# A change to a kernel

A Trainium2 kernel in raw Bass. Each change is traced through the code before it is run; then its result is given, and at the end why.

## The inputs

From the reference program:

~~~python
kernel_name = 'mk_flamingo_gated_d1_seqx_r4_3ad7b4'
~~~

The reference program's inputs, by name, type and shape:

~~~text
x: float32 [32, 100, 256]
ctx_1024: float32 [32, 361, 256]
mask_BxSxS2_bf1: bool [32, 100, 361]
g_xattn: float32 [1]
g_ffn: float32 [1]
L0_xattn_Wq: float32 [256, 256]
L0_xattn_bq: float32 [256]
L0_xattn_Wk: float32 [256, 256]
L0_xattn_bk: float32 [256]
L0_xattn_Wv: float32 [256, 256]
L0_xattn_bv: float32 [256]
L0_xattn_Wo: float32 [256, 256]
L0_xattn_bo: float32 [256]
L0_ffn_q_w: float32 [1024, 256]
L0_ffn_k_w: float32 [1024, 256]
L0_ffn_v_w: float32 [64, 256, 128]
L0_ffn_o_w: float32 [64, 128, 256]
L0_ffn_sel_v_w: float32 [64, 256]
L0_ffn_sel_o_w: float32 [64, 256]
L0_ffn_route_scale: float32 [1]
~~~

## The kernel

This version passes the check below. Parts that the changes do not touch are left out, as marked.

~~~python
from contextlib import ExitStack
import concourse.bass as bass
from concourse import mybir
F32 = mybir.dt.float32
F16 = mybir.dt.float16
U8 = mybir.dt.uint8
I32 = mybir.dt.int32
ALU = mybir.AluOpType
ACT = mybir.ActivationFunctionType
AX = mybir.AxisListType.X
NB, SQ, SK, D = 32, 100, 361, 256
T = NB * SQ
P = 128
NT = T // P
DC = D // P
XH, XD = 16, 16
XG = P // XD
KC = 3
CLOSE = 4
HEAD = (0, 2, 4, 6, 1, 3, 5, 7, 8, 10, 12, 14, 9, 11, 13, 15)
# ... lines 21 to 23 left out
H, E, PD = 8, 8, 128
# ... lines 25 to 29 left out
NW = 400
NC = T // NW
def at_least(eng, sem, value):
    if not isinstance(value, int) or value > 0:
        eng.wait_ge(sem, value)
def pass_wait(eng, passed):
    eng.sem_inc(passed, 1)
class Batch:
    def __init__(self, n, par, half):
        self.n, self.par, self.half = n, par, half
    def next(self):
        return Batch(self.n + 1, 1 - self.par, self.half + self.par)
    def before(self):
        return Batch(self.n - 1, 1 - self.par, self.half - (1 - self.par))
def fixed(n):
    return Batch(n, n % 2, n // 2)
def batches(eng, body, tail=4):
# ... lines 47 to 53 left out
def is_first(b):
    return isinstance(b.n, int) and b.n == 0
def is_last(b):
    return isinstance(b.n, int) and b.n == NB - 1
# ... lines 58 to 67 left out
class Store:
# ... lines 69 to 72 left out
    def psum(self, name, shape):
        return self.ctx.enter_context(self.nc.psum_tensor(name, shape, F32))
# ... lines 75 to 110 left out
def stage_queries(nc, k, sems, cross, big, x, g_xattn, g_ffn, wq_t, bq, ctx_t, weights, biases, q_parts):
    with ExitStack() as ctx:
# ... lines 113 to 136 left out
        def tiles(g):
# ... lines 138 to 146 left out
        def sync(sp, between):
# ... lines 148 to 175 left out
            for g in range(4):
                between(g)
                cut = slice(g * T // 4, (g + 1) * T // 4)
                sp.wait_ge(s_hi, DC * NC // 4 * (g + 1))
                sp.dma_start(q_parts[0, :, cut].rearrange("(c p) t -> p c t", p=P),
                             qhi[:, :, cut]).then_inc(s_out[g], 16)
                sp.wait_ge(s_lo, DC * NC // 4 * (g + 1))
                sp.dma_start(q_parts[1, :, cut].rearrange("(c p) t -> p c t", p=P),
                             qlo[:, :, cut]).then_inc(s_out[g], 16)
        def gpsimd(pool):
# ... lines 186 to 190 left out
            pool.memset(cross.qst[:, :, :, :], 0.0).then_inc(s_zero, 1)
# ... lines 192 to 210 left out
        def vector(dve, between):
# ... lines 212 to 235 left out
            for n in range(DC * NC):
# ... lines 237 to 241 left out
        def scalar(act, between):
# ... lines 243 to 246 left out
            def copy_turned(t):
                act.wait_ge(s_t, t + 1)
                act.activation(xnt[:, :, t * P:(t + 1) * P],
                               pt[:, t % 2, 0:DC * P].rearrange("p (c n) -> p c n", c=DC),
                               ACT.Copy).then_inc(s_xnt, 1)
            root(0)
            for t in tiles(0):
# ... lines 254 to 273 left out
        def tensor(pe, between):
            def turn(t):
                pe.wait_ge(s_xn, t + 1)
                at_least(pe, s_xnt, t - 1)
# ... lines 278 to 282 left out
            for t in tiles(0):
                turn(t)
            for g in range(GROUPS):
# ... lines 286 to 288 left out
                for n in units(g):
                    c, w = n % DC, n // DC
                    at_least(pe, s_lo, n - 3)
# ... lines 292 to 301 left out
        programs.vector, programs.scalar, programs.tensor = vector, scalar, tensor
        programs.s_weights, programs.s_split, programs.s_tanh = s_cw, s_clo, s_tanh
        programs.s_zero, programs.s_stored = s_zero, s_out
        return programs
def stage_cross(nc, k, sems, queries, cross, f, x, ctx_t, mask, q_parts, k_parts, big, mv, x1, sel_t, q_t, k_t):
# ... lines 307 to 312 stand in the diff
        if lag <= i < XH + lag:
            work(b, i - lag)
        elif i < lag and not is_first(b):
            work(b.before(), i - lag + XH)
    with ExitStack() as ctx:
# ... lines 318 to 320 left out
        qst, vz, ex = cross.qst, cross.vz, cross.ex
        ones, bvb, tgbo, khi, klo = cross.ones, cross.bvb, cross.tgbo, cross.khi, cross.klo
        kst, mraw, mbias, xb, xbias = cross.kst, cross.mraw, cross.mbias, cross.xb, cross.xbias
        x1b = big[0:SQ, :].rearrange("p (b d) -> p b d", d=D)
        st, smv = m.sbuf("c_st", [SQ, 6]), m.sbuf("c_smv", [SQ, 2, 2])
        sm = m.sbuf("c_sm", [SQ, 4, SK])
        nmax = m.sbuf("c_nmax", [SQ, 4])
        ext = m.sbuf("c_ext", [KW, RING, KC * SQ])
        den = m.sbuf("c_den", [SQ, 2, XH])
        rden = m.sbuf("c_rden", [SQ, XH])
        rdx = m.sbuf("c_rdx", [SQ, XH, XD])
        rt = m.sbuf("c_rt", [P, DC * SQ])
        an = m.sbuf("c_an", [P, DC * SQ])
        anh, anl = (m.sbuf(f"c_an{n}", [P, DC * SQ], F16) for n in ("hi", "lo"))
# ... lines 335 to 343 stand in the diff
            held.sems(f"c_s_{n}", 2) for n in ("ctx", "kwh", "kwl", "kst", "qst", "mask", "x", "st"))
        s_k, s_khi, s_klo, s_v, s_vz, s_mb, s_xb = (
            held.sem(f"c_s_{n}") for n in ("k", "khi", "klo", "v", "vz", "mb", "xb"))
        s_s, s_sm, s_ex, s_t, s_extd, s_exta, s_pv = (
            held.sem(f"c_s_{n}") for n in ("s", "sm", "ex", "tr", "extd", "exta", "pv"))
# ... lines 349 to 352 left out
        def x1_at(b):
            return x1b[:, b.n, :] if leaves(b) else x1s[:, b.par, :]
# ... lines 355 to 358 left out
        s_rd, s_rdx, s_r, s_rt, s_an, s_o, s_x1 = (
            held.sem(f"c_s_{n}") for n in ("rd", "rdx", "r", "rt", "an", "o", "x1"))
        def wait_copy(eng, b, h):
            if h < 0:
                if is_first(b):
                    return
                b, h = b.before(), h + XH
# ... lines 366 to 368 left out
            else:
                eng.wait_ge(s_extd, (XH - len(ACT_COPIES)) * b.n + h + 1 - by_act)
        def sync_programs(sp):
            def load_ctx(b):
                at_least(sp, s_cl, b.n - 1)
# ... lines 374 to 376 left out
            def load_queries(b):
                at_least(sp, s_s, XH * (b.n - 1))
                for ab in range(2):
                    for r in range(4):
                        row = 64 * ab + XD * r
                        src = q_parts[r // 2, :, bass.ds(b.n * SQ, SQ)].rearrange(
                            "(j a d) q -> a d j q", a=2, d=XD)
                        sp.dma_start(qst[row:row + XD, b.par, ab::2, :], src[ab]).then_inc(s_qst[b.par], 16)
            def load_rest(b):
                at_least(sp, s_mb, b.n - 1)
                pass_wait(sp, s_pass_sp)
                sp.dma_start(mraw[:, b.par, :], mask[b.n, :, :]).then_inc(s_mask[b.par], 16)
                at_least(sp, s_xb, b.n - 1)
                sp.dma_start(xb[:, b.par, :], x[bass.ds(b.n * SQ, SQ), :]).then_inc(s_x[b.par], 16)
            def stack_keys(b):
                for part, done, src, landed in ((0, s_khi, khi, s_kwh), (1, s_klo, klo, s_kwl)):
                    sp.wait_ge(done, DC * (b.n + 1))
                    sp.dma_start(k_parts[b.par, :, part, :, :].rearrange("a p s -> p a s"),
                                 src[:, b.par, :, :]).then_inc(landed[b.par], 16)
                at_least(sp, s_s, XH * (b.n - 1))
                for landed in (s_kwh, s_kwl):
                    sp.wait_ge(landed[b.par], 16 * (b.half + 1))
                for ab in range(2):
                    src = k_parts[b.par, ab, :, :, :].rearrange("t (d j) s -> (t d) j s", d=XD)
                    for pair in range(2):
                        row = 64 * ab + 2 * XD * pair
                        sp.dma_start(kst[row:row + 2 * XD, b.par, :, :], src).then_inc(s_kst[b.par], 16)
            def store(b):
                sp.wait_ge(s_x1, b.n + 1)
                sp.dma_start(x1[bass.ds(b.n * SQ, SQ), :], x1_at(b)).then_inc(s_st[b.par], 16)
# ... lines 407 to 444 left out
            def rest():
# ... lines 446 to 451 left out
        def gpsimd(pool):
# ... lines 453 to 474 left out
            def spread(b):
# ... lines 476 to 478 left out
                pool.tensor_copy(rdx[:, :, :], rden[:, :].unsqueeze(2).broadcast_to([SQ, XH, XD])
                                 ).then_inc(s_rdx, 1)
            def normalize_pair(b):
# ... lines 482 to 484 left out
                for n in (b, b.next()):
# ... lines 486 to 488 left out
                for n in (b, b.next()):
# ... lines 490 to 492 left out
            PART = H * PD // PARTS
# ... lines 494 to 501 left out
            def split_router(n):
                w, part = divmod(n, PARTS)
                src = f.wst[:, w, :, part * PART:(part + 1) * PART]
                cut = slice(w * H * PD + part * PART, w * H * PD + (part + 1) * PART)
                pool.wait_ge(f.s_loaded[n // 2], 16)
                pool.tensor_scalar(f.qkhi[:, :, cut], src, WS, None, ALU.mult).then_inc(f.s_high, 1)
                pool.wait_ge(f.s_high, n + 2)
                pool.tensor_scalar(src, src, WS, None, ALU.mult).then_inc(f.s_scaled, 1)
                pool.wait_ge(f.s_scaled, n + 2)
                pool.tensor_tensor(f.qklo[:, :, cut], src, f.qkhi[:, :, cut],
                                   ALU.subtract).then_inc(f.s_low, 1)
            def body(b):
                if not is_first(b):
                    spread(b.before())
                bias_x(b)
                if has_three_before(b) and b.par:
                    normalize_pair(b.before().before().before())
# ... lines 519 to 528 left out
            widen_mask(fixed(0))
            pool.wait_ge(queries.s_weights, 48)
            pool.tensor_scalar(woh[:, :, :], wo[:, :, :], WS, None, ALU.mult).then_inc(s_woh, 1)
            split(fixed(2))
            pool.wait_ge(s_tg, 3)
            batches(pool, body, TAIL)
            spread(fixed(NB - 1))
        def vector_programs(dve):
# ... lines 537 to 543 left out
            def key_lo(b, c):
                dve.wait_ge(s_khi, DC * b.n + c + 1)
                at_least(dve, s_kwl[b.par], 16 * b.half)
                dve.scalar_tensor_tensor(out=klo[:, b.par, c, :], in0=p_p[:, c, 0:SK],
                                         scalar=bkc[:, c:c + 1], in1=khi[:, b.par, c, :],
                                         op0=ALU.add, op1=ALU.subtract).then_inc(s_klo, 1)
            def masked(b, h):
                if h == 0:
                    dve.wait_ge(s_mb, b.n + 1)
                dve.wait_ge(s_s, XH * b.n + h + 1)
# ... lines 554 to 560 stand in the diff
                if h in ACT_COPIES:
                    return
                dve.wait_ge(s_t, XH * b.n + h + 1)
                at_least(dve, s_pv, XH * b.n + h + 1 - RING)
                dve.tensor_copy(ext[:, h % RING, :], p_t[0:KW, h % 2, 0:KC * SQ]).then_inc(s_extd, 1)
            def invert(b):
                dve.wait_ge(s_ex, XH * (b.n + 1))
                at_least(dve, s_rdx, b.n)
                dve.reciprocal(rden[:, :], den[:, b.par, :]).then_inc(s_rd, 1)
            def normalize(b):
# ... lines 571 to 577 stand in the diff
            def residual(b):
                dve.wait_ge(s_o, b.n + 1)
                dve.wait_ge(s_xb, b.n + 1)
                if not leaves(b):
# ... lines 582 to 588 stand in the diff
                dve.wait_ge(s_x1, b.n + 1)
                at_least(dve, s_mv, b.n)
                pass_wait(dve, s_pass_dve)
                dve.bn_stats(st[:, :], x1_at(b)).then_inc(s_bn, 1)
            def mean_var(b):
                dve.wait_ge(s_bn, b.n + 1)
# ... lines 595 to 598 left out
            def start(n):
                if n in (0, 3):
                    for c in range(DC):
                        key_lo(fixed(n // 3), c)
                elif n == 4:
                    bias_values()
                elif n == 6:
# ... lines 606 to 611 left out
                    dve.tensor_scalar(tgbo[:, :], p_p[:, 0, 0:D], k.tanh_g[:, 0:1], None,
                                      ALU.mult).then_inc(s_tg, 1)
            def tail(b, step):
                if step == 0:
                    residual(b)
                if step == 1:
                    moments(b)
                if step == 2:
                    mean_var(b)
            def body(b):
                for i in range(XH):
                    lagging(b, i, LAG_C, copy_ext)
                    masked(b, i)
                    if i in (3, 5) and later(b, 2):
# ... lines 626 to 632 stand in the diff
                    if has_two_before(b):
                        tail(b.before().before(), i)
                    if is_last(b):
                        tail(b.before(), i - 13)
            def rest():
                dve.wait_ge(s_tg, 3)
                batches(dve, body)
                last = fixed(NB - 1)
                for i in range(XH, XH + LAG_C):
                    lagging(last, i, LAG_C, copy_ext)
                invert(last)
                normalize(last)
                attention_low(last)
                residual(last)
                moments(last)
                mean_var(last)
            return start, rest
        def scalar_programs(act):
            def key_hi(b, c):
                act.wait_ge(s_k, DC * b.n + c + 1)
                at_least(act, s_kwh[b.par], 16 * b.half)
                act.activation(khi[:, b.par, c, :], p_p[:, c, 0:SK], ACT.Identity,
                               bias=bkc[:, c:c + 1]).then_inc(s_khi, 1)
            def values(b, c):
                if c == 0:
                    at_least(act, s_pv, XH * (b.n - 1))
                act.wait_ge(s_v, KC * b.n + c + 1)
                rows = KW if c < KC - 1 else KL
                act.activation(vz[0:rows, b.par, c, :, 0:3:2, :],
                               p_p[0:rows, c % 2, 0:D].rearrange("p (j a d) -> p j a d", a=2, d=XD),
                               ACT.Copy, scale=1.0 / WS).then_inc(s_vz, 1)
            def exp(b, h):
                if h == 0:
                    at_least(act, s_rd, b.n - 1)
                act.wait_ge(s_sm, XH * b.n + h + 1)
                at_least(act, s_t, XH * b.n + h - 3)
                act.activation(ex[:, h % 4, 0:SK], sm[:, h % 4, :], ACT.Exp, scale=-1.0,
                               bias=nmax[:, h % 4:h % 4 + 1],
                               accum_out=den[:, b.par, HEAD[h]:HEAD[h] + 1]).then_inc(s_ex, 1)
            def attention_high(b):
                act.wait_ge(s_an, b.n + 1)
                act.activation(anh[:, :], an[:, :], ACT.Copy).then_inc(s_anh, 1)
# ... lines 675 to 681 stand in the diff
                        key_hi(fixed(n // 3), c)
                elif n == 1:
                    act.wait_ge(queries.s_zero, 2)
                    values(fixed(0), 0)
                    values(fixed(0), 1)
                elif n == 2:
                    values(fixed(0), 2)
            def copy_ext(b, h):
                if h not in ACT_COPIES:
                    return
                act.wait_ge(s_t, XH * b.n + h + 1)
                at_least(act, s_pv, XH * b.n + h + 1 - RING)
                act.activation(ext[:, h % RING, :], p_t[0:KW, h % 2, 0:KC * SQ], ACT.Copy
                               ).then_inc(s_exta, 1)
            def body(b):
                for i in range(XH):
# ... lines 698 to 700 left out
                    if i == 7 and not is_first(b):
                        copy_rt(b.before())
                    if i == 10 and not is_first(b):
                        attention_high(b.before())
                    if i in (8, 11, 14) and not is_last(b):
                        values(b.next(), (8, 11, 14).index(i))
                    exp(b, i)
            def rest():
                act.wait_ge(queries.s_zero, 3)
                batches(act, body)
                last = fixed(NB - 1)
                for i in range(XH, XH + LAG_E):
# ... lines 713 to 715 left out
                act.wait_ge(s_rt, NB)
                act.activation(warm[:, :], rt[:, 0:1], ACT.Sigmoid)
            return start, rest
        def tensor_programs(pe):
            def keys(b, c, kc):
                if kc == 0:
# ... lines 722 to 724 left out
                    at_least(pe, s_vz, KC * done - c)
                for i, (w, x) in enumerate(((whi, ctxh), (whi, ctxl), (wlo, ctxh))):
                    last = pe.matmul(p_p[:, c, 0:SK], w[:, 0, kc, c * P:(c + 1) * P],
# ... lines 728 to 731 left out
            def values(b, c, kc):
                if kc == 0:
                    if c == KC - 1:
                        pe.wait_ge(s_vz, KC * b.n + 1)
                    elif is_last(b):
                        pe.wait_ge(s_vz, KC * b.n)
                    else:
                        keyed = b.n if is_first(b) else b.n + 1
                        pe.wait_ge(s_klo, DC * keyed + c + 1)
                rows = KW if c < KC - 1 else KL
                for i, (x, w) in enumerate(((ctxh, whi), (ctxh, wlo), (ctxl, whi))):
                    last = pe.matmul(p_p[0:rows, c % 2, 0:D], x[:, b.par, kc, c * KW:c * KW + rows],
                                     w[:, 1, kc, :], start=kc == 0 and i == 0,
                                     stop=kc == DC - 1 and i == 2)
                if kc == DC - 1:
                    last.then_inc(s_v, 1)
            def scores(b, h):
# ... lines 749 to 756 stand in the diff
                wait_copy(pe, b, h - 2)
                for c in range(KC):
                    last = pe.transpose(p_t[0:KW, h % 2, c * SQ:(c + 1) * SQ],
                                        ex[:, h % 4, c * KW:(c + 1) * KW], k.ident[0:SQ, 0:SQ])
                last.then_inc(s_t, 1)
            def attend(b, h):
                if h % CLOSE != CLOSE - 1:
                    return
# ... lines 765 to 771 stand in the diff
                    if copied:
                        wait_copy(pe, b, copied[-1])
                for c in range(KC):
                    for n in range(first, h + 1):
# ... lines 776 to 782 stand in the diff
                        if c == KC - 1:
# ... lines 784 to 802 stand in the diff
                        keys(fixed(n // 3), m // DC, m % DC)
                elif n == 1:
                    for m in range(2 * DC):
                        values(fixed(0), m // DC, m % DC)
                elif n == 2:
                    for m in range(DC):
                        values(fixed(0), 2, m)
                elif n == 5:
                    pe.wait_ge(s_bvb, DC)
                    pe.wait_ge(s_klo, 2 * DC)
                    pe.wait_ge(queries.s_weights, 48)
                    for c in range(DC):
                        pe.matmul(p_p[:, 0, 0:D], bvb[:, c, :], wo[:, c, :], start=c == 0, stop=False)
                    pe.matmul(p_p[:, 0, 0:D], ones[0:1, :], bor[:, :], start=False,
                              stop=True).then_inc(s_bo, 1)
# ... lines 818 to 824 stand in the diff
                    if i in ahead and later(b, ahead[i][0]):
                        n, work, *args = ahead[i]
                        work(later(b, n), *args)
                    owed = behind_last if is_last(b) else behind
                    if i in owed and not is_first(b):
                        work, *args = owed[i]
                        work(b.before(), *args)
                    lagging(b, i, LAG_T, turn)
                    lagging(b, i, LAG_A, attend)
            def rest():
                pe.wait_ge(s_tg, 3)
                batches(pe, body)
                last = fixed(NB - 1)
                for i in range(XH, XH + LAG_A):
                    lagging(last, i, LAG_T, turn)
                    lagging(last, i, LAG_A, attend)
                turn_rden(last)
                for c in range(DC):
                    project(last, c)
            return start, rest
# ... lines 845 to 850 left out
def stage_attention_in(nc, queries, cross):
    with nc.Block() as block:
        @block.sync
        def _(sp):
            start, rest = cross.sync(sp)
            queries.sync(sp, start)
            rest()
# ... lines 858 to 862 left out
        def _(dve):
            start, rest = cross.vector(dve)
            queries.vector(dve, start)
            rest()
        @block.scalar
        def _(act):
            start, rest = cross.scalar(act)
            queries.scalar(act, start)
            rest()
        @block.tensor
        def _(pe):
            start, rest = cross.tensor(pe)
            queries.tensor(pe, start)
            rest()
def stage_experts_in(nc, k, sems, f, big, mv, v_t, rs, qk_out, v_out):
    with ExitStack() as ctx:
        m, held = Store(nc, ctx), Store(nc, sems)
        x1t = big[0:SQ, :].rearrange("p (b d) -> p b d", d=D)
# ... lines 881 to 884 left out
        m1, m2, top, tot = (m.sbuf(f"e_{n}", [P, NT * 2 * H]) for n in ("m1", "m2", "top", "tot"))
        order = m.sbuf("e_order", [P, E])
        rsb = m.sbuf("e_rs", [P, 1])
        VW = 2 * E * PD
# ... lines 889 to 896 left out
        rest = big[:, 2 * T:2 * T + 12 * PD].rearrange("p (a e d) -> p a e d", a=2, d=PD)
        tmp, tsum = rest[:, :, 0:4, :], rest[:, :, 4:6, :]
        tsum1 = m.sbuf("e_tsum1", [P, 2, PD])
        p_t = m.psum("e_pt", [P, 4, 512])
        p_v = m.psum("e_pv", [P, 2, 2, 512])
# ... lines 902 to 908 left out
        s_qk, s_qe, s_vhi, s_vlo, s_vp = (held.sem(f"e_s_{n}") for n in ("qk", "qe", "vhi", "vlo", "vp"))
# ... lines 910 to 919 left out
        QF = 4
        SPLIT = 9
        def sync(sp):
# ... lines 923 to 925 left out
            with sp.Fori(0, H) as i:
                for u in range(2):
                    sp.wait_ge(s_qe, QF + NC * (2 * i + u + 1))
# ... lines 929 to 994 left out
        def vector(dve):
# ... lines 996 to 1010 left out
            dve.wait_ge(s_p, NT)
# ... lines 1012 to 1075 left out
        def scalar(act):
            def probabilities(t):
                act.wait_ge(s_l, t + 1)
                act.activation(big[:, t * P:(t + 1) * P], p_q[:, (t - NT) % QF, 0:P], ACT.Sigmoid,
                               scale=1.0 / WS).then_inc(s_p, 1)
            for t in range(NB):
                bank, tok = turned(t)
                act.wait_ge(s_t, t + 1)
                act.activation(xhi[:, :, tok], bank, ACT.Copy).then_inc(s_xhi, 1)
# ... lines 1085 to 1088 left out
            act.sem_inc(s_qe, QF)
            with act.Fori(0, H) as i:
                for u in range(2):
                    act.wait_ge(s_qo[u], 16 * i + 16)
                    for c in range(NC):
                        act.wait_ge(s_qk, NC * (2 * i + u) + c + 1)
                        act.activation(qko[:, u, c * NW:(c + 1) * NW], p_q[:, c % QF, 0:NW],
                                       ACT.Copy).then_inc(s_qe, 1)
            act.sem_inc(s_av, 8)
            def unit(i, t, hh):
                n = 50 * i + 2 * t + hh
                act.wait_ge(s_vp, 2 * n + 2)
                act.wait_ge(s_ts, n + 1)
                for e in range(4):
                    gate = k.gates[:, bass.ds(t * P + 2 * E * i + E * hh + 4 + e, 1)]
                    act.activation(tmp[:, hh, e, :], p_v[:, hh, 1, e * PD:(e + 1) * PD], ACT.Copy,
                                   scale=gate).then_inc(s_av, 1)
            with act.Fori(0, H // 2 - 1) as i:
                with act.Fori(0, NT) as t:
# ... lines 1108 to 1113 left out
        def tensor(pe):
            def logits(t):
# ... lines 1116 to 1118 left out
                at_least(pe, s_p, t - QF + 1)
                tok = slice(t * P, (t + 1) * P)
                for n, (c, a, b) in enumerate((c, a, b) for c in range(DC)
                                              for a, b in ((xhi, shi), (xhi, slo), (xlo, shi))):
                    last = pe.matmul(p_q[:, (t - NT) % QF, 0:P], a[:, c, tok], b[:, c, :],
                                     start=n == 0, stop=n == 3 * DC - 1)
                last.then_inc(s_l, 1)
            for t in range(NB):
                if t >= NB - 2:
                    pe.wait_ge(s_xn, t - NB + 3)
                at_least(pe, s_xlo, t - 3)
# ... lines 1130 to 1137 left out
            def project(u):
                for w in range(NC):
                    if isinstance(u, int) and u == 0 and w < QF:
                        pe.wait_ge(s_p, NT - QF + w + 1)
                    else:
                        pe.wait_ge(s_qe, NC * u + w + 1)
                    tok = slice(w * NW, (w + 1) * NW)
                    for n, (c, a, b) in enumerate((c, a, b) for c in range(DC)
                                                  for a, b in ((qkhi, xhi), (qkhi, xlo), (qklo, xhi))):
                        last = pe.matmul(p_q[:, w % QF, 0:NW], a[:, c, bass.ds(u * PD, PD)],
                                         b[:, c, tok], start=n == 0, stop=n == 3 * DC - 1)
                    last.then_inc(s_qk, 1)
# ... lines 1150 to 1159 stand in the diff
                    else:
                        pe.wait_ge(s_av, 4 * n + 4)
                    col = 2 * DC * VW * i + E * PD * hh + half * 512
                    for j, (c, a, w) in enumerate((c, a, w) for c in range(DC)
                                                  for a, w in ((xhi, 0), (xhi, 1), (xlo, 0))):
                        last = pe.matmul(p_v[:, hh, half, :], a[:, c, bass.ds(t * P, P)],
                                         vw[:, bass.ds(col + (w * DC + c) * VW, 512)],
                                         start=j == 0, stop=j == 3 * DC - 1)
                    last.then_inc(s_vp, 1)
            with pe.Fori(0, H // 2 - 1) as i:
                with pe.Fori(0, NT) as t:
# ... lines 1171 to 1180 left out
        programs.s_gated_dve, programs.s_gated_act = s_ds, s_av
        return programs
def stage_attention_out(nc, k, sems, experts, x1, qk, v, o_w, y):
    SCALE = PD ** -0.5 / WS ** 2
    GB = 4
    GC = GB * SQ
    NGR = NB // GB
    TT = 3
    ACT_PAIRS = ((2,), (0, 3), (2,))
    DVE_PAIRS = tuple(tuple(q for q in range(4) if q not in a) for a in ACT_PAIRS)
    ACT_TURN, DVE_TURN = sum(map(len, ACT_PAIRS)), sum(map(len, DVE_PAIRS))
    ACT_HEAD = NGR * ACT_TURN + len(ACT_PAIRS[-1])
    DVE_HEAD = NGR * DVE_TURN + len(DVE_PAIRS[-1])
    PIECES = NGR // 2
    PIECE = E * D // PIECES
    class Tile:
        def __init__(self, h, j, place, last=False):
# ... lines 1198 to 1203 left out
    def place(b):
        return bass.ds(b.n % (2 * NGR) * GC, GC)
    def first_head(eng, group, last_pair, piece=lambda h, buf, jj: None):
        for b in range(NGR):
            group(fixed(b), [(lambda t=t: last_pair(t)) for t in range(TT * b, TT * b + TT)])
# ... lines 1209 to 1211 left out
        last_pair(NT - 1)
    def heads(eng, group, tile, piece, rest, end=lambda x: None):
        def turns(h, buf, more, jj):
            for u in range(2):
                tiles = [Tile(h, 2 * jj + u, p) for p in range(TT)]
                if more:
                    group(Batch(NGR * (h + 1) + 2 * jj + u, u, NGR // 2 * (h + 1) + jj),
                          [(lambda x=x: tile(h, buf, x)) for x in tiles])
                    if u == 0:
                        piece(h + 1, 1 - buf, jj)
                else:
                    for p, x in enumerate(tiles):
                        tile(h, buf, x)
                        if not (isinstance(jj, int) and u == 0):
                            end(Tile(h, 2 * jj + u - 1, p))
        def head(h, buf, more):
            if not more:
                rest()
                turns(h, buf, more, 0)
            with eng.Fori(0 if more else 1, NGR // 2) as jj:
                turns(h, buf, more, jj)
            tile(h, buf, Tile(h, NGR, 0, last=True))
            if not more:
                for p in range(TT):
                    end(Tile(h, NGR - 1, p))
                end(Tile(h, NGR, 0, last=True))
        with eng.Fori(0, H // 2 - 1) as i:
            head(2 * i, 0, True)
            head(2 * i + 1, 1, True)
        head(H - 2, 0, True)
        head(H - 1, 1, False)
    with ExitStack() as ctx:
# ... lines 1244 to 1248 left out
        wst = m.sbuf("o_wst", [P, E * D])
        tmp = m.sbuf("o_tmp", [P, ACT_TURN, 2, D])
        chi, clo = (m.sbuf(f"a_c{n}", [P, 2 * T], F16) for n in ("hi", "lo"))
        whi, wlo = (m.sbuf(f"o_w{n}", [P, 2, E * D], F16) for n in ("hi", "lo"))
        main = m.sbuf("o_main", [P, NT, D])
        side = m.sbuf("o_side", [P, NT, D])
        p_s = m.psum("a_ps", [P, 2, 512])
        p_t, p_c = (m.psum(f"a_p{n}", [P, 512]) for n in "tc")
        p_y = m.psum("o_py", [P, 4, 2, D])
# ... lines 1258 to 1261 left out
        s_g = experts.s_gates
# ... lines 1263 to 1268 left out
        def load_qk(sp, b):
            h, tok = b.n // NGR, bass.ds(b.n % NGR * GC, GC)
            at_least(sp, s_s, b.n - 1)
            pass_wait(sp, s_pass_sp)
            sp.dma_start(qb[:, b.par, :], qk[h, :, tok]).then_inc(s_q[b.par], 16)
            sp.dma_start(kb[:, b.par, :], qk[h + H, :, tok]).then_inc(s_k[b.par], 16)
        def load_piece(sp, h, jj):
            sp.dma_start(wst[:, bass.ds(jj * PIECE, PIECE)],
                         o_w[:, bass.ds(h * E * D + jj * PIECE, PIECE)]).then_inc(s_w, 16)
        def sync_first(sp):
            load_qk(sp, fixed(0))
            load_qk(sp, fixed(1))
            for jj in range(PIECES):
                load_piece(sp, 0, jj)
        def load_v(sp, b):
            h, tok = b.n // NGR, bass.ds(b.n % NGR * GC, GC)
            at_least(sp, s_c, b.n - 1)
            pass_wait(sp, s_pass_sp)
            sp.dma_start(vb[:, b.par, :, :], v[tok, bass.ds(h * PD, PD)].rearrange(
                "(i q) d -> q i d", i=GB)).then_inc(s_v[b.par], 16)
        def sync(sp, store_values):
# ... lines 1290 to 1293 left out
            def groups(h, jj, last=False):
                for u in range(2):
                    b = Batch(NGR * h + 2 * jj + u, u, NGR // 2 * h + jj)
                    if not (last and u == 1):
                        load_qk(sp, b.next())
                    load_v(sp, b)
            def weights(h, jj):
                sp.wait_ge(s_wlo, PIECES * h + jj)
                pass_wait(sp, s_pass_sp)
                load_piece(sp, h, jj)
            load_v(sp, fixed(0))
            load_v(sp, fixed(1))
            load_qk(sp, fixed(2))
# ... lines 1307 to 1309 left out
            for b in range(2, NGR):
                load_qk(sp, fixed(b + 1))
                load_v(sp, fixed(b))
                while 5 * (stored + 1) < TT * b + 1:
                    store_values(stored)
                    stored += 1
# ... lines 1316 to 1324 stand in the diff
            with sp.Fori(0, NGR // 2 - 1) as jj:
                groups(H - 1, jj)
                weights(H - 1, jj)
            groups(H - 1, NGR // 2 - 1, last=True)
            weights(H - 1, NGR // 2 - 1)
            cuts = (0, 5, 10, 15, 20, NT - 1, NT)
# ... lines 1331 to 1335 left out
        def gpsimd(pool, last_pair):
# ... lines 1337 to 1341 left out
            def tile(h, buf, x):
# ... lines 1343 to 1351 left out
            def group(b, tiles):
                for i, one in enumerate(tiles):
                    one()
                    if i == 0:
                        normalize(b)
                if not tiles:
                    normalize(b)
            CLEARED = TT * (NGR - 1)
# ... lines 1360 to 1363 left out
            first_head(pool, group, beside)
            pool.memset(side[:, CLEARED:NT, :], 0.0).then_inc(s_pool, POOL_AHEAD)
            heads(pool, group, tile, lambda h, buf, jj: None, lambda: None)
        def vector(dve, last_pair):
            dve.sem_inc(s_side, DVE_AHEAD)
            def maxima(b):
                dve.wait_ge(s_s, b.n + 1)
                dve.tensor_reduce(out=mx[:, b.par, :], in_=p_s[0:SQ, b.par, 0:GC].rearrange(
                    "p (i s) -> p i s", i=GB), axis=AX, op=ALU.max).then_inc(s_mx, 1)
                dve.wait_ge(s_mx, b.n + 1)
                at_least(dve, s_ex, b.n - 1)
                dve.tensor_scalar(mxs[:, b.par, :], mx[:, b.par, :], -SCALE, None,
                                  ALU.mult).then_inc(s_mxs, 1)
            def invert(b):
                dve.wait_ge(s_ex, b.n + 1)
                at_least(dve, s_n, b.n - 1)
                dve.reciprocal(rsum[:, b.par, :], sums[:, b.par, :]).then_inc(s_rs, 1)
            def copy_ext(b):
                dve.wait_ge(s_t, b.n + 1)
                at_least(dve, s_c, b.n)
                dve.tensor_copy(ext[:, :], p_t[0:SQ, 0:GC]).then_inc(s_ext, 1)
            def low(b, col):
                dve.wait_ge(s_hi, b.n + 1)
                dve.tensor_tensor(clo[:, col], p_c[:, 0:GC], chi[:, col],
                                  ALU.subtract).then_inc(s_lo, 1)
            def tile(h, buf, x):
                dve.wait_ge(s_pool, 2 * (x.act + len(ACT_PAIRS[x.place])))
                for r, q in enumerate(DVE_PAIRS[x.place]):
                    n = x.dve + r
                    dve.wait_ge(s_p, 4 * NT * h + 4 * x.t + q + 1)
# ... lines 1394 to 1401 left out
            def group(b, tiles):
                maxima(b)
                if not is_first(b):
                    copy_ext(b.before())
                if tiles:
                    tiles[0]()
                invert(b)
                if not is_first(b):
                    low(b.before(), place(b.before()))
                for one in tiles[1:]:
                    one()
            def piece(h, buf, jj):
                dve.wait_ge(s_whi, PIECES * h + jj + 1)
# ... lines 1415 to 1420 left out
            dve.wait_ge(s_clear, NGR - 1)
            dve.wait_ge(s_x, 80)
            def rest():
# ... lines 1424 to 1432 left out
        def scalar(act, last_pair):
# ... lines 1434 to 1444 left out
            def high(b, col):
                act.wait_ge(s_c, b.n + 1)
                act.activation(chi[:, col], p_c[:, 0:GC], ACT.Copy).then_inc(s_hi, 1)
            def tile(h, buf, x):
                for r, q in enumerate(ACT_PAIRS[x.place]):
                    act.wait_ge(s_p, 4 * NT * h + 4 * x.t + q + 1)
                    if r == 0:
                        before = len(ACT_PAIRS[-1 if x.last else (x.place - 1) % TT])
                        act.wait_ge(s_pool, POOL_AHEAD + 2 * (x.act - before))
                    for j in range(2):
                        gate = k.gates[:, bass.ds(x.t * P + HE + h * E + 2 * q + j, 1)]
                        act.activation(tmp[:, slot(x, r), j, :], p_y[:, q, j, :], ACT.Copy,
                                       scale=gate).then_inc(s_av, 1)
            def group(b, tiles):
                exps(b)
                if tiles:
                    tiles[0]()
                if not is_first(b):
                    high(b.before(), place(b.before()))
                for one in tiles[1:]:
                    one()
            def piece(h, buf, jj):
                act.wait_ge(s_w, 16 * (PIECES if isinstance(h, int) and h == 0 else PIECES * h + jj + 1))
                cut = bass.ds(jj * PIECE, PIECE)
                act.activation(whi[:, buf, cut], wst[:, cut], ACT.Copy, scale=WS).then_inc(s_whi, 1)
            first_head(act, group, last_pair, piece)
            act.wait_ge(s_g, 1)
            def rest():
                b = fixed(NB * H // GB - 1)
                high(b, place(b))
            heads(act, group, tile, piece, rest)
        def tensor(pe, last_pair):
            def scores(b):
                pe.wait_ge(s_q[b.par], 16 * (b.half + 1))
                pe.wait_ge(s_k[b.par], 16 * (b.half + 1))
                at_least(pe, s_ex, b.n - 1)
                for i in range(GB):
                    cut = slice(i * SQ, (i + 1) * SQ)
                    last = pe.matmul(p_s[0:SQ, b.par, cut], qb[:, b.par, cut], kb[:, b.par, cut],
                                     start=True, stop=True)
                last.then_inc(s_s, 1)
            def turn(b):
                pe.wait_ge(s_n, b.n + 1)
                at_least(pe, s_ext, b.n)
# ... lines 1489 to 1492 left out
            def attend(b):
                pe.wait_ge(s_v[b.par], 16 * (b.half + 1))
                pe.wait_ge(s_ext, b.n + 1)
                at_least(pe, s_lo, b.n)
# ... lines 1497 to 1500 left out
            def tile(h, buf, x):
                if x.place == 0:
                    pe.wait_ge(s_wlo, PIECES * (h + 1))
                    pe.wait_ge(s_lo, NGR * h + NGR - 1)
                if not x.last and x.place == TT - 1:
                    pe.wait_ge(s_lo, NGR * h + NGR)
                before = TT - 1 if x.place == 0 or x.last else x.place - 1
                for q in range(4):
                    if q in ACT_PAIRS[before]:
                        left = len(ACT_PAIRS[before]) - 1 - ACT_PAIRS[before].index(q)
                        pe.wait_ge(s_av, 2 * (ACT_AHEAD + x.act - left))
                    else:
                        left = len(DVE_PAIRS[before]) - 1 - DVE_PAIRS[before].index(q)
                        pe.wait_ge(s_side, DVE_AHEAD + x.dve - left)
                    cut = slice(2 * D * q, 2 * D * (q + 1))
                    for j, (a, b) in enumerate(((chi, whi), (chi, wlo), (clo, whi))):
                        last = pe.matmul(p_y[:, q, :, :].rearrange("p j d -> p (j d)"),
# ... lines 1518 to 1527 stand in the diff
                    attend(b.before())
                for one in tiles[1:]:
                    one()
            def rest():
                b = fixed(NB * H // GB - 1)
# ... lines 1533 to 1541 stand in the diff
        return programs
def stage_experts(nc, e, o):
    with nc.Block() as block:
        @block.sync
        def _(sp):
            e.sync(sp)
# ... lines 1548 to 1563 left out
def constants(nc, ctx):
# ... lines 1565 to 1571 left out
    k.gates = m.sbuf("gates", [P, NT * 2 * HE])
    return k
def cross_inputs(nc, ctx):
    c = Constants()
    m = Store(nc, ctx)
    c.w = m.sbuf("c_w", [P, 3, DC, D])
    c.bkc, c.bvc = m.sbuf("c_bk", [P, DC]), m.sbuf("c_bv", [P, DC])
    c.bor = m.sbuf("c_bo", [1, D])
    c.whi, c.wlo = (m.sbuf(f"c_w{n}", [P, 2, DC, D], F16) for n in ("hi", "lo"))
    c.ctxb = m.sbuf("c_ctx", [P, 2, DC, SK])
    c.ctxh, c.ctxl = (m.sbuf(f"c_ctx{n}", [P, 2, DC, SK], F16) for n in ("hi", "lo"))
    c.qst = m.sbuf("c_qst", [P, 2, XH, SQ], F16)
    c.vz = m.sbuf("c_v", [KW, 2, KC, XH // 2, 3, XD])
    c.ex = m.sbuf("c_ex", [SQ, 4, SKP])
    c.ones, c.bvb, c.tgbo = m.sbuf("c_ones", [P, P]), m.sbuf("c_bvb", [P, DC, P]), m.sbuf("c_tgbo", [P, D])
    c.woh, c.wol = (m.sbuf(f"c_wo{n}", [P, DC, D], F16) for n in ("hi", "lo"))
    c.tgw = m.sbuf("c_tgw", [P, 1])
    c.khi, c.klo = (m.sbuf(f"c_k{n}", [P, 2, DC, SK], F16) for n in ("hi", "lo"))
    c.kst = m.sbuf("c_kst", [P, 2, XH // 2, SK], F16)
    c.mraw, c.mbias = m.sbuf("c_mraw", [SQ, 2, SK], U8), m.sbuf("c_mbias", [SQ, 2, SK])
    c.xb, c.xbias = m.sbuf("c_xb", [SQ, 2, D]), m.sbuf("c_xbias", [SQ, 2, D])
# ... lines 1593 to 1603 left out
def flamingo(nc, x, ctx_t, mask, g_xattn, g_ffn, wq, bq, wk, bk, wv, bv, wo, bo, sel, qw, kw, vw, ow, rs, y):
    def scratch(name, shape, dt=F32):
        return nc.dram_tensor(name, shape, dt, kind="Internal").ap()
    q_parts = scratch("q_parts", [2, D, T], F16)
    k_parts = scratch("k_parts", [2, DC, 2, P, SK], F16)
    x1 = scratch("x1", [T, D])
    qk = scratch("qk", [2 * H, PD, T])
    v = scratch("v", [T, H * PD])
    with ExitStack() as ctx, ExitStack() as sems:
        k = constants(nc, ctx)
        with ExitStack() as inner:
            m = Store(nc, inner)
            big = m.sbuf("big", [P, NB * D])
# ... lines 1617 to 1626 left out
def kernel(**inputs):
# ... lines 1628 to 1659 left out
    args = [nc.dram_tensor(n, a.shape, mybir.dt.from_np(a.dtype), kind="ExternalInput").ap()
# ... lines 1661 to 1665 left out
~~~

## The check

Each version is built for the chip and then run in the instruction-level simulator with its race detector on. The run must end, and the outputs must be finite and agree with the reference within bounds. A version can fail by a data race, a semaphore race, a deadlock, NaN or inf, wrong values, a read of memory that it has not written, or a refusal by the build. The simulator fills memory that was never written with NaN and refuses most reads of bytes that still belong to an earlier tile. The race detector takes semaphore waits and drains, with what follows from them, as order. Queue order serves between TensorE's matmuls and transposes, except in the row-tile case below; on another engine it does not order a compute instruction's write after an earlier compute instruction's read, whatever the distance. It also counts as data races, when nothing orders them, two engines on one PSUM bank and 32-partition quadrant, reads included; two matmuls from different row tiles of one tiling mode into one bank and quadrant; and two Pool instructions in which different Q7 cores both read or both write the same 16 partitions, the cores being counted from each operand's start partition. A wait on an engine's compute instruction covers its earlier compute instructions. Most reads of SBUF or PSUM bytes last written under another tensor's name are refused, padding included.

## Change 1, to the kernel above

~~~diff
--- before.py
+++ after.py
@@ -307,6 +307,8 @@
     LAG_T, LAG_C, LAG_E, LAG_A = 4, 5, 4, 6
     RING = 2 * CLOSE
     RT = 256
+    BANK = (0, 1, 2) * 4 + (0, 1, 2, 1)
+    BACK = tuple(next(d for d in range(1, XH) if BANK[h - d] == BANK[h]) for h in range(XH))
     ACT_COPIES = (1, 4, 7, 10, 13, 15)
     TAIL = 12
     def lagging(b, i, lag, work):
@@ -335,9 +337,9 @@
         woh, wol, tgw = cross.woh, cross.wol, cross.tgw
         x1s, xt = (m.sbuf(f"c_x1{n}", [SQ, 2, D]) for n in "st")
         warm = m.sbuf("c_warm", [P, 1])
-        p_s = m.psum("c_ps", [P, 2, 512])
+        p_s = m.psum("c_ps", [P, 3, 512])
         p_t = m.psum("c_pt", [P, 2, 512])
-        p_a = m.psum("c_pa", [P, 2, 512])
+        p_a = m.psum("c_pa", [P, 512])
         p_p = m.psum("c_pp", [P, 2, 512])
         s_one, s_bvb, s_bo, s_tg = (held.sem(f"c_s_{n}") for n in ("one", "bvb", "bo", "tg"))
         s_ctx, s_kwh, s_kwl, s_kst, s_qst, s_mask, s_x, s_st = (
@@ -554,7 +556,7 @@
                 at_least(dve, s_ex, XH * b.n + h - 3)
                 pass_wait(dve, s_pass_dve)
                 dve.tensor_tensor_reduce(
-                    out=sm[:, h % 4, :], in0=p_s[0:SQ, h % 2, 0:SK], in1=mbias[:, b.par, :],
+                    out=sm[:, h % 4, :], in0=p_s[0:SQ, BANK[h], 0:SK], in1=mbias[:, b.par, :],
                     scale=-0.25 / WS, scalar=BIG, op0=ALU.add, op1=ALU.min,
                     accum_out=nmax[:, h % 4:h % 4 + 1]).then_inc(s_sm, 1)
             def copy_ext(b, h):
@@ -571,7 +573,7 @@
                 dve.wait_ge(s_pv, XH * (b.n + 1))
                 dve.wait_ge(s_rt, b.n + 1)
                 at_least(dve, s_o, b.n)
-                dve.tensor_tensor(an[:, :], p_a[:, b.par, 0:DC * SQ], rt[:, :], ALU.mult).then_inc(s_an, 1)
+                dve.tensor_tensor(an[:, :], p_a[:, 0:DC * SQ], rt[:, :], ALU.mult).then_inc(s_an, 1)
             def attention_low(b):
                 dve.wait_ge(s_anh, b.n + 1)
                 dve.tensor_tensor(anl[:, :], an[:, :], anh[:, :], ALU.subtract).then_inc(s_anl, 1)
@@ -582,7 +584,7 @@
                     dve.wait_ge(s_kept, b.n + 1)
                     dve.wait_ge(s_st[b.par], 16 * (b.half + 1))
                     pass_wait(dve, s_pass_dve)
-                dve.scalar_tensor_tensor(out=x1_at(b), in0=p_a[0:SQ, b.par, 0:D],
+                dve.scalar_tensor_tensor(out=x1_at(b), in0=p_a[0:SQ, RT:RT + D],
                                          scalar=tgw[0:SQ, 0:1], in1=xbias[:, b.par, :],
                                          op0=ALU.mult, op1=ALU.add).then_inc(s_x1, 1)
             def moments(b):
@@ -626,7 +628,7 @@
                         key_lo(later(b, 2), i // 5)
                     if i == 2 and not is_first(b):
                         invert(b.before())
-                    if i == 9 and not is_first(b):
+                    if i == 8 and not is_first(b):
                         normalize(b.before())
                     if i == 11 and not is_first(b):
                         attention_low(b.before())
@@ -675,7 +677,7 @@
             def copy_rt(b):
                 act.wait_ge(s_r, b.n + 1)
                 at_least(act, s_an, b.n)
-                act.activation(rt[:, :], p_a[:, b.par, RT:RT + DC * SQ], ACT.Copy).then_inc(s_rt, 1)
+                act.activation(rt[:, :], p_a[:, RT:RT + DC * SQ], ACT.Copy).then_inc(s_rt, 1)
             def start(n):
                 if n in (0, 3):
                     for c in range(DC):
@@ -749,8 +751,8 @@
                 if h == 0:
                     pe.wait_ge(s_kst[b.par], 64 * (b.half + 1))
                     pe.wait_ge(s_qst[b.par], 128 * (b.half + 1))
-                at_least(pe, s_sm, XH * b.n + h - 1)
-                pe.matmul(p_s[0:SQ, h % 2, 0:SK], qst[:, b.par, HEAD[h], :], kst[:, b.par, HEAD[h] // 2, :],
+                at_least(pe, s_sm, XH * b.n + h + 1 - BACK[h])
+                pe.matmul(p_s[0:SQ, BANK[h], 0:SK], qst[:, b.par, HEAD[h], :], kst[:, b.par, HEAD[h] // 2, :],
                           start=True, stop=True).then_inc(s_s, 1)
             def turn(b, h):
                 pe.wait_ge(s_ex, XH * b.n + h + 1)
@@ -765,7 +767,7 @@
                 first = h - CLOSE + 1
                 if first == 0:
                     pe.wait_ge(s_vz, KC * (b.n + 1))
-                    at_least(pe, s_x1, b.n - 1)
+                    at_least(pe, s_an, b.n)
                 mine = range(first, h + 1)
                 for by_act in (False, True):
                     copied = [n for n in mine if (n in ACT_COPIES) == by_act]
@@ -776,7 +778,7 @@
                         head = HEAD[n]
                         row, col, odd = 32 * (head % XG // 2), SQ * (head // XG), head % 2
                         v = vz[:, b.par, c, head // 2, :, :].rearrange("p a d -> p (a d)")
-                        last = pe.matmul(p_a[row:row + 32, b.par, col:col + SQ],
+                        last = pe.matmul(p_a[row:row + 32, col:col + SQ],
                                          v[:, XD * odd:XD * odd + 32],
                                          ext[:, n % RING, c * SQ:(c + 1) * SQ],
                                          start=odd == 0 and c == 0, stop=odd == 1 and c == KC - 1)
@@ -784,19 +786,23 @@
                             last.then_inc(s_pv, 1)
             def turn_rden(b):
                 pe.wait_ge(s_rdx, b.n + 1)
+                at_least(pe, s_x1, b.n)
                 for c in range(DC):
                     src = rdx[:, c * XG:(c + 1) * XG, :].rearrange("p h d -> p (h d)")
-                    last = pe.transpose(p_a[:, b.par, RT + c * SQ:RT + (c + 1) * SQ], src,
+                    last = pe.transpose(p_a[:, RT + c * SQ:RT + (c + 1) * SQ], src,
                                         k.ident[0:SQ, 0:SQ])
                 last.then_inc(s_r, 1)
             def project(b, c):
                 if c == 0:
                     pe.wait_ge(s_anl, b.n + 1)
                 for i, (a, w) in enumerate(((anh, woh), (anh, wol), (anl, woh))):
-                    last = pe.matmul(p_a[0:SQ, b.par, 0:D], a[:, c * SQ:(c + 1) * SQ], w[:, c, :],
+                    last = pe.matmul(p_a[0:SQ, RT:RT + D], a[:, c * SQ:(c + 1) * SQ], w[:, c, :],
                                      start=c == 0 and i == 0, stop=c == DC - 1 and i == 2)
                 if c == DC - 1:
                     last.then_inc(s_o, 1)
+            def project_whole(b):
+                for c in range(DC):
+                    project(b, c)
             def start(n):
                 if n in (0, 3):
                     for m in range(DC * DC):
@@ -818,7 +824,7 @@
             ahead = {0: (2, keys, 0, 0), 2: (2, keys, 0, 1), 3: (2, keys, 1, 0), 4: (2, keys, 1, 1),
                      6: (1, values, 0, 0), 7: (1, values, 0, 1), 8: (1, values, 1, 0), 10: (1, values, 1, 1), 11: (1, values, 2, 0), 12: (1, values, 2, 1)}
             behind = {6: (turn_rden,), 14: (project, 0), 15: (project, 1)}
-            behind_last = {6: (turn_rden,), 12: (project, 0), 13: (project, 1)}
+            behind_last = {6: (turn_rden,), 9: (project_whole,)}
             def body(b):
                 for i in range(XH):
                     scores(b, i)
@@ -1150,10 +1156,12 @@
             project(0)
             with pe.Fori(1, 2 * H) as u:
                 project(u)
-            pe.wait_ge(s_qe, QF + 2 * H * NC)
+            pe.wait_ge(s_qe, QF + 2 * H * NC - 2)
             pe.wait_ge(s_vlo, H)
             def unit(i, t, hh):
                 n = 50 * i + 2 * t + hh
+                if hh == 1:
+                    pe.wait_ge(s_qe, QF + 2 * H * NC)
                 for half in range(2):
                     if half == 0:
                         pe.wait_ge(s_ds, n + 1)
@@ -1316,9 +1324,17 @@
             while stored < 5:
                 store_values(stored)
                 stored += 1
+            load_qk(sp, fixed(NGR + 1))
+            weights(1, 0)
             for g in range(5):
                 sp.wait_ge(experts.s_values_stored[g], 16 * (1 + H // 2))
-            with sp.Fori(1, H - 1) as h:
+            load_v(sp, fixed(NGR))
+            load_qk(sp, fixed(NGR + 2))
+            load_v(sp, fixed(NGR + 1))
+            with sp.Fori(1, NGR // 2) as jj:
+                groups(1, jj)
+                weights(1, jj)
+            with sp.Fori(2, H - 1) as h:
                 with sp.Fori(0, NGR // 2) as jj:
                     groups(h, jj)
                     weights(h, jj)
@@ -1518,10 +1534,13 @@
                                          a[:, bass.ds(buf * T + x.t * P, P)], b[:, buf, cut],
                                          start=j == 0, stop=j == 2)
                     last.then_inc(s_p, 1)
-            def group(b, tiles):
+            def group(b, tiles, after_values=False):
                 scores(b)
                 if not is_first(b):
                     turn(b.before())
+                if after_values:
+                    pe.wait_ge(experts.s_gated_dve, 2 + NT * H)
+                    pe.wait_ge(experts.s_gated_act, 8 + 4 * NT * H)
                 if tiles:
                     tiles[0]()
                 if not is_first(b):
@@ -1533,9 +1552,7 @@
                 turn(b)
                 attend(b)
             first_head(pe, group, last_pair)
-            pe.wait_ge(experts.s_gated_dve, 2 + NT * H)
-            pe.wait_ge(experts.s_gated_act, 8 + 4 * NT * H)
-            heads(pe, group, tile, lambda h, buf, jj: None, rest)
+            heads(pe, lambda b, tiles: group(b, tiles, after_values=True), tile, lambda h, buf, jj: None, rest)
         programs = Programs()
         programs.sync_first, programs.sync, programs.gpsimd = sync_first, sync, gpsimd
         programs.vector, programs.scalar, programs.tensor = vector, scalar, tensor
~~~

### Trace

1. The hunks in order.
 - `BANK`, `BACK`: new tuples over 16 heads.
 - `p_s` goes from 2 to 3 PSUM banks, and `p_a` from 2 banks to 1.
 - `masked` reads `p_s[.., BANK[h], ..]`.
 - `normalize` reads `p_a[:, 0:200]`. `residual` reads `p_a[0:100, 256:512]`.
 - DVE `body`: `normalize` moves from i = 9 to i = 8.
 - `copy_rt` reads `p_a[:, 256:456]`.
 - `scores` writes bank `BANK[h]` and waits `s_sm` by `BACK[h]`.
 - `attend` waits `s_an` at `b.n` instead of `s_x1`, and writes the single `p_a`.
 - `turn_rden` gains a wait on `s_x1`. `project` writes columns 256:512. `project_whole` is new.
 - `behind_last` becomes turn_rden at 6 and project_whole at 9.
 - Experts: the `s_qe` wait is 2 lower, with the full wait at hh == 1.
 - Attention out: sync loads of head 1 are peeled, and the gated waits move into `group`.

2. PSUM space. `p_s`, `p_t`, `p_a`, `p_p` were 2+2+2+2 = 8 banks and are 3+2+1+2 = 8. `p_a` needs columns up to RT + D = 512, exactly one bank of fp32. The space question closes.

3. `BACK` by hand. BANK = 0,1,2,0,1,2,0,1,2,0,1,2,0,1,2,1. Negative indices wrap to the previous batch: h=0 meets bank 0 at index 12, so 4; h=1 meets bank 1 at index 15, so 2; h=2 meets bank 2 at 14, so 4; h=3 to 14 give 3; h=15 meets 13, so 2. Scores (b,0) wait `s_sm >= 16b - 3`, which is masked(b-1,12), the last reader of bank 0. For h=15 the wait is 16b + 14, masked(b,13). The score banks are protected.

4. Order of `p_a` users on the PE. In body(b), attend runs at lag 6 for h = 3, 7, 11, 15: (b,3) at i=9, (b,7) at i=13, (b,11) at i=1 of body(b+1), (b,15) at i=5 of body(b+1). turn_rden(b) is at i=6 of body(b+1), and project(b) at 14 and 15 of body(b+1). Do `start` flags break an open sum, since the Trainium skill's PSUM page says the flag clears a whole bank in the written quadrants? HEAD gives 0,2,4,6 then 1,3,5,7, so the column-0 pairs open at i=9 and close at i=13. Project runs at 14 and 15 with no attend between. The column-100 pairs open at i=1 and close at i=5, before turn_rden at 6. No open group is cleared.

5. attend(b,3) against the readers of batch b-1. It waits `at_least(pe, s_an, b.n)`. normalize(b-1) is that increment, and it waited `s_rt` of copy_rt(b-1), so both reads are finished. Closed for those two readers.

6. residual(b-1) is the third reader. DVE body(b+1) runs `tail(b.before().before(), i)`, so residual(b-1) is at i=0 of body(b+1), after `masked(b+1,0)`. It reads `p_a[0:SQ, RT:RT + D]`, partitions 0-99, all four quadrants. On the PE, attend(b,11) at i=1 of body(b+1) writes rows 0, 32, 64, 96 of that same bank. Is there an order? Take b=1: residual(0) and attend(1,11), both in body(2).
 - Waits of attend(1,11): `first` is 8, so the `s_an` branch is skipped. It has `wait_copy` for head 10 (ACT) and head 11 (DVE).
 - copy_ext(1,11) has DVE lag 5, so it falls at i=0 of body(2) as the first call, before `masked(2,0)` and before residual(0). The wait does not reach residual.
 - Waits earlier in the PE queue: scores(2,1) needs `s_sm >= 32 + 2 - 2 = 32`, masked(1,15), earlier still. turn(1,13) needs `s_ex >= 30` and copy 11. The keys call at i=0 has waits at left-out lines 722-724; its printed wait is on `s_vz`, incremented by ACT.
 - In the other direction, residual(0) waits `s_o >= 1`, project(0) at the end of body(1), `s_xb`, `s_kept` and `s_st`; nothing of attend(1,11).
 - The new `at_least(pe, s_x1, b.n)` sits in turn_rden(1) at i=6, after attend(1,11) and attend(1,15) have been issued.
 Earlier the two parities kept batch 0 and batch 1 in different banks. Now a TensorE write and a VectorE read of one bank and quadrant have no order. The columns differ (100:200 against 256:512), yet the Trainium skill's PSUM page gives a collision on bank and quadrant regardless of address. The suspicion stands as a data race, first at body(2) and again in each following batch.

7. DVE and PE in the other new order. In body(b), normalize at i=8 needs `s_rt` from ACT i=7, which needs turn_rden at PE i=6, which needs `s_rdx` (spread after invert at DVE i=2) and `s_x1 >= b-1` (residual(b-2) at DVE i=0). PE reaches i=6 with masked(b,3) done. No cycle in ordinary batches.

8. Last batch, b = 31. PE at i=9 runs scores(31,9), then `project_whole(30)`, whose first call waits `s_anl >= 31`. That increment is attention_low(30), called in DVE body at `i == 11`, after masked(31,10) and masked(31,11). masked(31,10) needs `s_s >= 16*31 + 11`, the increment of scores(31,10) at PE i=10, which is behind project_whole. PE waits for DVE and DVE waits for PE: a cycle. Before, project was at 12 and 13, past DVE i=11. So a deadlock also stands, in batch 31 on every schedule.

9. Remaining hunks briefly. In the experts, `QF + 2*H*NC - 2` lets hh == 0 start with two of the last `qe` copies still running, and hh == 1 then waits for all. Which banks `p_v` takes relative to the p_q banks rests on left-out lines, so no fault is read there.

10. Attention out, sync. The first head has loaded through group 8 (`load_qk(b + 1)` with b up to NGR-1 = 7). The peeled code loads qk 9 and 10 and v 8 and 9, then `groups(1, jj)` from jj=1 starts at b=10 with qk 11 and v 10. The sequence has neither gap nor repeat. `weights(1,0)` is followed by jj = 1..3. The gated waits moved after `scores` and `turn` still precede `tiles[0]()`, the first `p_y` write; bank aliasing with the experts' PSUM is not traced here.

11. Weighing. Two faults stand. The unordered attend(1,11) write against the residual(0) read of the single `p_a` bank is met in batch 2, because no wait in either queue joins them. The project_whole cycle is certain but is reached only in batch 31, after the race has occurred many times. With the race detector on, the forecast is a data race as a PSUM bank conflict, with the hang as the second possibility.

Verdict before the run: it fails with a data race (chance of passing: 2 in 100).

### Result

The version failed with a data race.

~~~text
PsumBankConflict: PSUM bank conflict (core 0): DVE READ(c_pa) and the earlier PE WRITE(c_pa) both use PSUM bank 5, partitions 0-31, and nothing orders them: the earlier instruction is PE instruction #399 and engine DVE is only synchronized with PE instructions through #384.
Prior Instruction I-4221 :  PE Matmult out=[dt.float32@c_pa_set+100:[[512, 32], [1, 100]]] in=[dt.float32@c_ext_set+100:[[2400, 121], [1, 100]], dt.float32@c_v_set+1728:[[2304, 121], [1, 32]]] start_tensor_calc=False stop_tensor_calc=False tile_size=(128, 32) tile_position=(0, 0) 
Current Instruction I-1793 : DVE TensorScalarPtr out=[dt.float32@c_x1s_set:[[512, 100], [1, 256]]] in=[dt.float32@c_pa_set+256:[[512, 100], [1, 256]], dt.float32@c_tgw_set:[[1, 100], [1, 1]], dt.float32@c_xbias_set:[[512, 100], [1, 256]]] op0=AluOpType.mult reverse0=False op1=AluOpType.add reverse1=False apply_transpose=False is_tensor_scalar_addr=False is_scalar_tensor_tensor=True is_tensor_tensor_scan=False negate_second_output=False  update:S[c_s_x1]++1
~~~

## Trying a fix

Step 6 holds: I-4221, PE #399, is an `attend` write at c_pa+100; I-1793 is `residual` reading c_pa+256, synchronized through #384. `attend` at h = 11 must wait on `s_x1`, before that bank write. Step 8's cycle also holds; i = 14 avoids it and follows attend(31,7), keeping its sums.

~~~diff
--- before.py
+++ after.py
@@ -769,4 +769,6 @@
                     pe.wait_ge(s_vz, KC * (b.n + 1))
                     at_least(pe, s_an, b.n)
+                if first == 2 * CLOSE:
+                    at_least(pe, s_x1, b.n)
                 mine = range(first, h + 1)
                 for by_act in (False, True):
@@ -825,5 +827,5 @@
                      6: (1, values, 0, 0), 7: (1, values, 0, 1), 8: (1, values, 1, 0), 10: (1, values, 1, 1), 11: (1, values, 2, 0), 12: (1, values, 2, 1)}
             behind = {6: (turn_rden,), 14: (project, 0), 15: (project, 1)}
-            behind_last = {6: (turn_rden,), 9: (project_whole,)}
+            behind_last = {6: (turn_rden,), 14: (project_whole,)}
             def body(b):
                 for i in range(XH):
~~~

residual(b-1) needs only the previous body's projection, so attend(b,11) can wait for it. In batch 31, DVE does masked(31,13) before residual(30), while PE at i = 14 needs only masked(31,11), so no cycle appears. attend(31,7) has closed its groups, and attend(31,11) waits for residual(30). No space is added. Left-out waits on `s_kept` and the experts' bank aliasing remain the risk, since the early stop hid those later stages. Chance of passing: 77 in 100.

The patched version passed the check.

The run confirms that the patch cures the race; it was not run on a chip. The move to i = 14 was not tested alone and gives up the early projection. Two forecast claims are too narrow: "needs only the previous body's projection" omits `s_xb`, plus `s_kept` and `s_st` where `leaves(b)` is false; "needs only masked(31,11)" omits `attention_low(30)`, on which `project_whole` waits. The wait on `s_kept` in `residual` is itself printed; its increment is left out. The `s_x1` wait in `turn_rden` is now redundant.

## Why change 1 failed

The Trainium skill's PSUM page makes bank and quadrant decide: a TensorE write and a VectorE read that overlap in time raise `PSUM_COLLISION` even on disjoint columns, and can return wrong data, so the kernel can go wrong on a chip too (not run). In the passing kernel `b.par` put neighbouring batches in different banks, and `s_x1` at `b.n - 1` guarded their reuse.

The trace in hindsight. Step 6 decided it, and the run settles its doubt: the pair, the skipped `s_an` branch and the late `s_x1` wait all hold. Step 8's cycle follows from the printed lines: `project_whole(30)` at i = 9 needs `s_anl` 31, which DVE gives after `masked(31,10)`, and that needs 507 on `s_s`, from PE i = 10. The failing version stopped before it, so it was not seen to hang. Step 11 counts one fault too few: with `project_whole(30)` at i = 9, `attend(31,3)` and `attend(31,7)` would write the bank after it with no wait that covers `residual(30)`. The move to i = 14 puts the projection behind `attend(31,7)`.

The patched version avoids the cycle, since `attention_low(30)` needs nothing from PE at i = 14 or later, and `residual(30)` comes after `masked(31,13)`, so scores(31,15) is not held back. Step 9 rested on left-out lines, and step 10 did not trace the aliasing; the passing run reports no fault there.

To carry over. When two parities of a PSUM tensor are folded into one bank, list every reader of the previous batch and find, for each later matmul into that bank and a quadrant that the reader touches, a wait that covers the reader before the matmul issues, whatever the columns. Then check the last batch by itself, where the order of the calls differs.
